# A change to a kernel

A Trainium2 kernel in raw Bass. Each change is traced through the code before it is run; then its result is given, and at the end why.

## The inputs

The reference program's inputs, by name, type and shape:

~~~text
x: float32 [4, 1024, 256]
ctx_1024: float32 [4, 154, 256]
g_xattn: float32 [1]
g_ffn: float32 [1]
L0_xattn_wq: float32 [16, 256, 16]
L0_xattn_bq: float32 [16, 16]
L0_xattn_wk: float32 [16, 256, 16]
L0_xattn_bk: float32 [16, 16]
L0_xattn_wv: float32 [16, 256, 16]
L0_xattn_bv: float32 [16, 16]
L0_xattn_wo: float32 [256, 256]
L0_xattn_bo: float32 [256]
L0_ffn_router_w: float32 [256, 16]
L0_ffn_expert_bias: float32 [16]
L0_ffn_shared_w1: float32 [1, 256, 1024]
L0_ffn_shared_w2: float32 [1, 256, 1024]
L0_ffn_shared_w3: float32 [1, 1024, 256]
L0_ffn_routed_w1: float32 [16, 256, 256]
L0_ffn_routed_w2: float32 [16, 256, 256]
L0_ffn_routed_w3: float32 [16, 256, 256]
~~~

## The kernel

This version passes the check below. Parts that the changes do not touch are left out, as marked.

~~~python
from contextlib import ExitStack
import concourse.bass as bass
from concourse import mybir
F32 = mybir.dt.float32
F32R = mybir.dt.float32r
I32 = mybir.dt.int32
U32 = mybir.dt.uint32
ALU = mybir.AluOpType
ACT = mybir.ActivationFunctionType
AX = mybir.AxisListType.X
P = 128
QUAD = 32
CHUNK_TILES = 4
CH = CHUNK_TILES * P
# ... lines 15 to 29 left out
PREV = {
    "PV3": (-1,), "PC3": (-1,), "OT3": (2.84,), "NM3": (-1,), "C1": (4.78,), "W0": (6.97,), "W1": (7.43,),
    "S2": (0.05, 0.17, 0.55, 0.84), "A2": (8.12,), "P2": (15.19,), "L2": (10.91, 11.09, 11.41, 11.87), "RO": (19.95,),
    "X0": (12.87,), "XX": (13.97,), "TO": (19.95,), "RT": (14.81,),
# ... lines 34 to 42 left out
LATER = {
    "PE": {},
    "ACT": {"C0": 31.91, "C1": 0.69, "L1": 1.38, "L2": 1.2, "PC": 5.13, "PC3": 1.24, "Q0": 0.8, "Q1": 0.76,
        "RT": 0.96, "ST": 1.27, "X0": 1.09, "XX": 0.79},
# ... lines 47 to 76 left out
def bank_of(q, kind):
    if kind in ("ST", "SA", "SE", "SF"):
        return "S"
    if kind in ("PV", "PV3", "VB"):
        return "PV"
    if q < 0 and kind in ("CT", "KB"):
        return "S"
    if q == -2 and kind == "Q1":
        return "S"
    if kind in ("W0", "W1", "Q0", "Q1", "RT"):
        return "M"
    if kind in ("CT", "KB", "N0", "N1", "X0", "XX", "C0", "C1", "MT"):
        return "T"
    return None
def bank_table(chunks, ring):
    table, last, turn = {}, {}, 0
    for q in range(-2, chunks + 1):
        for kind, u in step_events(q, chunks, "PE"):
            bank = bank_of(q, kind)
            if bank is None:
                continue
            at = 0
            if bank == "S":
                at, turn = turn % ring, turn + 1
            table[q, kind, u] = at, last.get((bank, at))
            last[bank, at] = q, kind, u
    return table
def flamingo_block(nc, x, ctx_in, g_xattn, g_ffn, wq, bq, wk, bk, wv, bv, wo, bo,
                   router_w, expert_bias, sw1, sw2, sw3, rw1, rw2, rw3, out):
    B, SQ, D = x.shape
# ... lines 107 to 115 left out
    NT, NCH = T // P, T // CH
# ... lines 117 to 119 left out
    KW = 2 * KP + HALF
# ... lines 121 to 123 left out
    SH = sw1.shape[2]
    HT = SH // P
# ... lines 126 to 141 left out
    TILES = (TOPK * T - E) // P + E
# ... lines 143 to 158 left out
    FIRST = 4
    act_at = KC * 2 * SH + HT * D
    LATE = E - 4 * KC * CH // (RH // P * D)
    h_done, silu_ready, prod_ready = sem("h_done"), sem("silu_ready"), sem("prod_ready")
# ... lines 163 to 172 left out
    tg = sbuf("tg", [P, 2])
    x_sb = sbuf("x_sb", [P, NT, D])
    x_chunks = x_sb[:].rearrange("p (c t) d -> p c t d", t=CHUNK_TILES)
    shared_w = sbuf("shared_w", [P, KC * 2 * SH + HT * D])
    s12 = shared_w[:, 0:KC * 2 * SH].rearrange("p (c u n) -> p c u n", c=KC, u=2)
    s3 = shared_w[:, KC * 2 * SH:].rearrange("p (m d) -> p m d", m=HT)
    with ExitStack() as st:
# ... lines 180 to 184 left out
        s12_hi = over("q_st0", 0, "s12_hi", [P, KC, 2, SH], F32R)
        s3_hi = over("q_st1", 0, "s3_hi", [P, HT, D], F32R)
        s12_lo = over("shared_w", 0, "s12_lo", [P, KC, 2, SH], F32R)
        s3_lo = over("shared_w", KC * 2 * SH, "s3_lo", [P, HT, D], F32R)
# ... lines 189 to 193 left out
        assert at + 5 * 2 * KP <= KC * 2 * SH + HT * D
# ... lines 195 to 217 left out
        ctxnT = sb("ctxnT", [P, KC, CH])
        xn2c = sb("xn2c", [P, 4, D])
# ... lines 220 to 225 left out
        xn2T = sb("xn2T", [P, KC, CH])
# ... lines 227 to 229 left out
        act_s, act_hi, act_lo = ([over("q_st0", act_at + (4 * part + i) * CH, f"{name}{i}", [P, CH], dt) for i in range(4)]
                                 for name, part, dt in (("act_s", 0, F32), ("act_hi", 1, F32R), ("act_lo", 0, F32R)))
        first_x, first_hi = place["q_st0"] + 4 * xT_at, place["q_st0"] + 4 * (xT_at + 2 * KC * CH)
        assert place["mT"] <= first_x and first_x + 4 * KC * CH <= place["xnT"]
        assert place["xnT"] <= first_hi and first_hi + 4 * KC * CH <= place["ql"]
        assert place["q_st1"] < place["q_st0"] + 4 * act_at and place["wq_sb"] == place["q_st0"] + 4 * (act_at + 4 * CH)
        zeros = sb("zeros", [P, D])
        no_home = sb("no_home", [P, TILES, 2], I32)
        bias_sb, iota_e = sb("bias_sb", [P, E]), sb("iota_e", [P, E])
        exp_neg, score, sel = (sb(n, [P, 4, E]) for n in ("exp_neg", "score", "sel"))
        best, best_at = sb("best", [P, 4, 8]), sb("best_at", [P, 4, 8], U32)
        best_f = sb("best_f", [P, 4, TOPK])
        gated = over("no_home", 0, "gated", [P, 4, TOPK, E])
        homes_cleared = sem("homes_cleared")
        T0, M, PV = ps("T0"), ps("M"), ps("PV")
        RING = 5
        S = [ps(f"S{i}") for i in range(RING)]
        banks = bank_table(NCH, RING)
# ... lines 248 to 253 stand in the diff
        slots_cleared = sem("slots_cleared")
        gates_loaded, tg_ready = sem("gates_loaded"), sem("tg_ready")
        ctx_loaded = sem("ctx_loaded")
        ctxT_done, ctxT_ready = sem("ctxT_done"), sem("ctxT_ready")
        kT_done, kf_ready, kf_padded = sem("kT_done"), sem("kf_ready"), sem("kf_padded")
        v_stored = sem("v_stored")
        kh_ready, kl_ready, k_stored = sem("kh_ready"), sem("kl_ready"), sem("k_stored")
        kst_loaded = [sem(f"kst_loaded{i}") for i in range(2)]
        v_done, v_kept = sem("v_done"), sem("v_kept")
        v_loaded = sem("v_loaded")
        x_loaded = [sem(f"x_loaded{i}") for i in range(3)]
        ln_step, rstd_ready, xn_ready = sem("ln_step"), sem("rstd_ready"), sem("xn_ready")
        xn_transposed, xnT_ready = sem("xn_transposed"), sem("xnT_ready")
# ... lines 267 to 277 left out
        wo_done, att_ready = sem("wo_done"), sem("att_ready")
# ... lines 279 to 281 left out
        xn2_transposed, xn2T_ready = sem("xn2_transposed"), sem("xn2T_ready")
# ... lines 283 to 301 left out
        def keys_of(p):
            first = p * KW
            if p < HALF_PAIRS:
                return first, first + 2 * P, slice(first, first + 2 * SK)
            return first + 2 * RP, first - HALF, slice(first + 2 * (KP - SK), first + 2 * KP)
        def group_pairs(g):
            return g, HALF_PAIRS + g
        with nc.Block() as block:
            @block.sync
            def _(sp):
                def load_projection(w_sb, w, done):
                    for kc in range(KC):
                        sp.dma_start(w_sb[:, kc], w[:, kc * P:(kc + 1) * P, :].rearrange("h p d -> p h d")
                                     ).then_inc(done, 16)
                def load_x(first, last, done):
                    sp.dma_start(x_chunks[:, first:last], x_t[:, first:last]).then_inc(done, 16)
# ... lines 318 to 353 left out
                def load_remaining_values(b):
                    after(sp, pv_done, 8 * b)
                    sp.wait_ge(v_stored, 16 * (b + 1))
                    for j in range(4):
                        at = HALF * (j // 2) + 2 * (RP - REM) * (j // 2) + j % 2
                        first = 8 * (j // 2) + j % 2
                        sp.dma_start(v_rem[at:at + 2 * REM - 1:2, :, QUAD * j:QUAD * j + HV],
                                     value_rows[b, :, first:first + 7:2, :]).then_inc(v_loaded, 16)
# ... lines 362 to 373 left out
                def step(q):
# ... lines 375 to 381 left out
                    for kind, u in step_events(q, NCH, "SP"):
# ... lines 383 to 401 left out
                        if kind == "RO":
                            sp.wait_ge(xn2_ready, q)
                            sp.dma_start(xn2_rows[:, chunk_tiles(r), :], xn2c[:]).then_inc(xn2_stored, 16)
                        if kind == "TO":
                            sp.wait_ge(xn2T_ready, 2 * q)
                            sp.dma_start(xn2T_cols[:, :, r * CH:(r + 1) * CH], xn2T[:]).then_inc(xn2T_stored, 16)
                        if kind == "ZS":
                            count = TILES // NCH // len(BACK["ZS"])
                            first = q * (TILES // NCH) + u * count
                            part = slice(first, first + count)
# ... lines 412 to 437 left out
            def _(pool):
# ... lines 439 to 444 left out
                def select(ap, pattern, base, mult):
                    const(g.affine_select(out=ap, in_=ap, compare_op=ALU.not_equal, fill=1.0, base=base,
                                          pattern=pattern, channel_multiplier=mult))
# ... lines 448 to 465 left out
                def route_step(r, u):
# ... lines 467 to 473 left out
                    if u == 8:
                        pool.wait_ge(homes_cleared, 16)
                        last = g.tensor_tensor(gated[:], hot[:, t], score[:].rearrange(
                            "p t (o e) -> p t o e", o=1).to_broadcast([P, 4, TOPK, E]), ALU.mult)
                    if u == 10:
                        last = g.tensor_tensor(gate[:, t, :], gate[:, t, :], tg[:, 1:2].rearrange(
                            "p (t k) -> p t k", t=1).to_broadcast([P, 4, TOPK]), ALU.mult)
# ... lines 481 to 486 left out
                def step(q):
                    n, e, r = q + 1, q + 2, q - 1
                    for kind, u in step_events(q, NCH, "POOL"):
                        if kind == "P1":
# ... lines 491 to 494 left out
                            g.tensor_tensor(nb[:], nm[:], rstd[:], ALU.mult).then_inc(rstd_ready, 1)
                        if kind == "P2":
# ... lines 497 to 500 left out
                            g.tensor_tensor(nb2[:], nm2[:], rstd2[:], ALU.mult).then_inc(rstd2_ready, 1)
# ... lines 502 to 515 left out
            def _(act):
# ... lines 517 to 519 left out
                for kc in range(KC):
                    act.dma_start(wk_sb[:, kc], wk[:, kc * P:(kc + 1) * P, :].rearrange("h p d -> p h d")
# ... lines 522 to 526 left out
                def keep_context(b):
                    act.wait_ge(ctxT_done, b + 1)
                    s.copy(ctxT[:, :, b, :], bank(min(b, 1) - 2, "CT", b)[:, 0:2 * SK].rearrange("p (c k) -> p c k", c=2)).then_inc(ctxT_ready, 1)
                def keep_keys(b):
                    keys_bank = bank(min(b, 1) - 2, "KB", b)
# ... lines 532 to 536 left out
                    for cols, keys in ((slice(RP, KP), slice(0, P)), (slice(RP - REM, RP), slice(P, SK))):
                        s.activation(kf[:, 1, cols], keys_bank[:, KP + keys.start:KP + keys.stop], ACT.Identity,
                                     bias=bk_sb[:, 1:2]).then_inc(kf_ready, 1)
                def keep_sums(q, g):
                    act.wait_ge(pv_done, 4 * q + g + 1)
                    after(act, o_done, 4 * q + g)
                    s.copy(oT[:], PV[:]).then_inc(oT_ready, 1)
                def high_weights(m):
                    if m == 0:
                        act.wait_ge(shared_w_loaded, 48)
                        act.wait_ge(st_done, 20 * (NCH - 1))
                    cols = slice(m * P, (m + 2) * P)
                    s.copy(s12_hi[:, :, :, cols], s12[:, :, :, cols]).then_inc(s12_hi_ready, 1)
                def high_down_weights(m):
                    act.wait_ge(st_done, 20 * NCH)
# ... lines 552 to 558 stand in the diff
                def step(q):
                    n, e, r = q + 1, q + 2, q - 1
                    if q == -1:
                        act.wait_ge(gates_loaded, 32)
                        s.activation(tg[:], gates[:], ACT.Tanh).then_inc(tg_ready, 1)
                    for kind, u in step_events(q, NCH, "ACT"):
                        if kind in ("C0", "C1"):
                            c = int(kind[1])
                            chunk = (q, r)[c]
                            act.wait_ge(ctxn_transposed, 2 * chunk + c + 1)
# ... lines 569 to 592 stand in the diff
                            after(act, q_done, 2 * e)
                            s.copy(xnT[:, c, :], T0[:]).then_inc(xnT_ready, 1)
                        if kind in ("Q0", "Q1"):
                            c = int(kind[1])
                            act.wait_ge(q_done, 2 * e + c + 1)
                            if e == 0 and c == 0:
                                act.wait_ge(wq_loaded, 16 * (KC + 1))
                            after(act, q_stored[c], 32 * e)
                            s.activation(qh[:, c, :], bank(q, kind)[:], ACT.Identity, bias=bq_sb[:, c:c + 1]).then_inc(qh_ready, 1)
                        if kind == "L1":
                            if u == 0:
                                act.wait_ge(rstd_ready, e + 1)
                                after(act, xn_transposed, 2 * e)
                            last = s.activation(xn[:, u, :], x_sb[:, e * CHUNK_TILES + u, :], ACT.Identity,
                                                bias=nb[:, u:u + 1], scale=rstd[:, u:u + 1])
                            if u == CHUNK_TILES - 1:
# ... lines 609 to 614 stand in the diff
                            if u == 0:
                                act.wait_ge(rstd2_ready, q)
                                after(act, xn2_transposed, 2 * r)
                                after(act, xn2_stored, 16 * r)
                            last = s.activation(xn2c[:, u, :], x_sb[:, r * CHUNK_TILES + u, :], ACT.Identity,
                                                bias=nb2[:, u:u + 1], scale=rstd2[:, u:u + 1])
                            if u == CHUNK_TILES - 1:
                                last.then_inc(xn2_ready, 1)
                                if r == NCH - 1:
                                    first_high(2)
                                    s.activation(warm_exp[:], tg[:], ACT.Exp)
                        if kind == "ST":
                            g, i = u // 5, u % 5
                            act.wait_ge(st_done, 20 * q + u + 1)
                            after(act, pv_done, 4 * q + g - 1)
                            s.activation(probs[:, g % 2, i, :], bank(q, "ST", u)[:], ACT.Exp, scale=SCALE).then_inc(probs_ready, 1)
                        if kind == "MT":
# ... lines 632 to 634 left out
                            s.activation(mT[:], T0[0:H, :], ACT.Copy, scale=-1.0).then_inc(mT_ready, 1)
# ... lines 636 to 645 left out
                        if q == NCH - 1 and kind == "ST" and u == 13:
                            act.wait_ge(xT_loaded[0], 16)
                            s.copy(xT_hi[0][:], xT[0][:]).then_inc(xT_hi_ready, 1)
# ... lines 649 to 651 left out
            def _(dve):
# ... lines 653 to 658 left out
                def split_keys(b):
# ... lines 660 to 662 left out
                    for i in range(2):
                        last = v.tensor_scalar(by_head[0][:, :, :, i], kf[:], head_mask[:, i:i + 1], None, ALU.mult)
                    last.then_inc(kh_ready, 1)
                    dve.wait_ge(kh_ready, b + 1)
                    for i in range(2):
                        last = v.scalar_tensor_tensor(by_head[1][:, :, :, i], kf[:], head_mask[:, i:i + 1],
                                                      by_head[0][:, :, :, i].bitcast(F32), ALU.mult, ALU.subtract)
# ... lines 670 to 683 left out
                def moments(q, st_, mv_, ve_, nm_, step_sem, ve_read):
# ... lines 685 to 690 left out
                    v.tensor_scalar(nm_[:], mv_[:, :, 0], -1.0, None, ALU.mult)
# ... lines 692 to 711 left out
                            hot[:, t], iota_e[:].rearrange("p (o u e) -> p o u e", o=1, u=1).to_broadcast(
                                [P, 4, TOPK, E]),
                            best_f[:].rearrange("p t (k o) -> p t k o", o=1).to_broadcast([P, 4, TOPK, E]), ALU.is_equal)
                    if u == 9:
                        last = v.reduce_sum(gate[:, t, :], gated[:], AX)
                    last.then_inc(route, 1)
                def low_weights(m):
                    dve.wait_ge(s12_hi_ready, m // 2 + 1)
                    w = (slice(None), slice(None), slice(None), slice(m * P, (m + 2) * P))
                    v.tensor_tensor(s12_lo[w], s12[w], s12_hi[w].bitcast(F32), ALU.subtract).then_inc(s12_lo_ready, 1)
                def low_down_weights():
                    for m in range(0, HT, 4):
                        dve.wait_ge(s3_hi_ready, m // 4 + 1)
                        v.tensor_tensor(s3_lo[:, m:m + 4, :], s3[:, m:m + 4, :], s3_hi[:, m:m + 4, :].bitcast(F32),
# ... lines 726 to 732 stand in the diff
                                    ).then_inc(act_ready, 1)
                def divide(q, g):
                    summed = PV[:].rearrange("p (t j d) -> p t j d", t=4, j=4)
                    dve.wait_ge(o_done, 4 * q + g + 1)
                    v.reciprocal(rden[:], summed[:, :, :, HD]).then_inc(rden_ready, 1)
                    dve.wait_ge(rden_ready, 4 * q + g + 1)
                    if g == 0:
                        after(dve, ctxn_transposed, 2 * q)
                    v.tensor_tensor(
                        ctxn[:, :, 4 * HD * g:4 * HD * (g + 1)].rearrange("p t (j d) -> p t j d", j=4),
                        summed[:, :, :, 0:HD],
                        rden[:].rearrange("p t (j o) -> p t j o", o=1).to_broadcast([P, 4, 4, HD]),
                        ALU.mult).then_inc(ctxn_ready, 1)
                def step(q):
                    n, e, r = q + 1, q + 2, q - 1
                    if q == 0:
                        dve.wait_ge(tg_ready, 1)
                        dve.wait_ge(rest_loaded, N_REST)
                        v.tensor_scalar(bo_sb[:], bo_sb[:], tg[:, 0:1], None, ALU.mult).then_inc(bo_ready, 1)
                    for kind, u in step_events(q, NCH, "DVE"):
                        if kind == "S1":
                            if u == 0:
                                dve.wait_ge(x_loaded[e % 3], 16 * (e // 3 + 1))
                            last = v.bn_stats(stats[:, u, :], row(e, u))
                            if u == CHUNK_TILES - 1:
                                last.then_inc(ln_step, 1)
                        if kind == "A1":
                            moments(e, stats, mv, ve, nm, ln_step, rstd_ready)
                        if kind in ("W0", "W1"):
                            c = int(kind[1])
                            if c == 0:
# ... lines 764 to 770 stand in the diff
                                dve.wait_ge(att_ready, 2 * r + u // 2 + 1)
                            last = v.bn_stats(stats2[:, u, :], row(r, u))
                            if u == CHUNK_TILES - 1:
                                last.then_inc(ln2_step, 1)
# ... lines 775 to 781 stand in the diff
                        if kind in ("Q0", "Q1"):
                            c = int(kind[1])
                            dve.wait_ge(qh_ready, 2 * e + c + 1)
                            v.scalar_tensor_tensor(ql[:, c, :], bank(q, kind)[:], bq_sb[:, c:c + 1], qh[:, c, :].bitcast(F32),
                                                   ALU.add, ALU.subtract).then_inc(ql_ready, 1)
                        if kind in ("SA", "SE", "SF"):
                            chunk, unit = max_event(q, kind, u)
                            t, p = max_unit(unit)
                            dve.wait_ge(sa_done, 32 * chunk + unit + 1)
                            if unit == 0:
                                after(dve, mT_done, chunk)
                            v.reduce_max(mx[:, t, :, p], bank(q, kind, u)[:, 0:2 * SK].rearrange(
# ... lines 794 to 810 stand in the diff
                            keep_values(u)
                        if q == NCH - 1 and kind == "ST" and u % 4 == 3 and u < 16:
                            low_weights(2 * (u // 4))
                        if q == NCH - 1 and kind == "ST" and u == 14:
                            dve.wait_ge(xT_hi_ready, 1)
                            v.tensor_tensor(xT_lo[0][:], xT[0][:], xT_hi[0][:].bitcast(F32), ALU.subtract
                                            ).then_inc(xT_ready, 1)
                for q in range(-2, NCH + 1):
                    step(q)
            @block.tensor
            def _(pe):
                mm, turn = nc.tensor.matmul, nc.tensor.transpose
                def bank_free(q, kind, u):
# ... lines 824 to 850 left out
                    if kind in ("W0", "W1"):
                        pe.wait_ge(att_ready, 2 * r + int(kind[1]) + 1)
                    if kind in ("X0", "XX"):
                        pe.wait_ge(xn2T_ready, 2 * r + (1 if kind == "X0" else 2))
                    if kind == "RT":
                        pe.wait_ge(logits_read, r + 1)
                def turn_context(b, into):
                    for c in range(KC):
                        turn(into[:, c * SK:c * SK + P], ctx_sb[:, 0, b, c * P:(c + 1) * P], ident[:])
                        last = turn(into[:, c * SK + P:(c + 1) * SK], ctx_sb[0:REM, 1, b, c * P:(c + 1) * P],
                                    ident[0:REM, 0:REM])
                    last.then_inc(ctxT_done, 1)
                def project_keys(b, into):
# ... lines 864 to 866 left out
                    for c in range(2):
                        for kc in range(KC):
                            last = mm(into[:, c * KP:c * KP + SK], wk_sb[:, kc, 8 * c:8 * c + 8, :].rearrange(
                                "p h d -> p (h d)"), ctxT[:, kc, b, :], start=kc == 0, stop=kc == KC - 1)
                        last.then_inc(kT_done, 1)
                def project_values(b):
# ... lines 873 to 875 left out
                    for r, keys in ((0, slice(0, P)), (1, slice(P, SK))):
                        for kc in range(KC):
                            last = mm(PV[0:keys.stop - keys.start, r * D:(r + 1) * D], ctxT[:, kc, b, keys],
                                      wv_sb[:, kc].rearrange("p h d -> p (h d)"), start=kc == 0, stop=kc == KC - 1)
                        last.then_inc(v_done, 1)
                def turn_chunk(into, src, c, done):
                    for t in range(CHUNK_TILES):
                        last = turn(into[:, t * P:(t + 1) * P], src[:, t, c * P:(c + 1) * P], ident[:])
                    last.then_inc(done, 1)
                def weigh_values(q, g):
# ... lines 886 to 890 left out
                    for j in range(4):
                        head = 8 * (j // 2) + 2 * g + j % 2
                        mm(PV[QUAD * j:QUAD * (j + 1), :], v_main[:, b, head, :], probs[:, g % 2, j, :],
                           start=True, stop=False)
                    mm(PV[:], v_rem[:, g, :], probs[:, g % 2, 4, :], start=False, stop=True
                       ).then_inc(pv_done, 1)
                def turn_sums(q, g):
                    pe.wait_ge(oT_ready, 4 * q + g + 1)
                    for t in range(CHUNK_TILES):
                        last = turn(PV[:, t * P:(t + 1) * P], oT[:, t * P:(t + 1) * P], ident[:])
                    last.then_inc(o_done, 1)
                def first_up(m):
                    if m == 0:
                        pe.wait_ge(xT_ready, 1)
                        pe.wait_ge(s12_lo_ready, HT // 2)
                    after(pe, prod_ready, m - 1)
# ... lines 907 to 913 stand in the diff
                    last.then_inc(h_done, 1)
                pe.wait_ge(consts_done, IDENT)
                pe.wait_ge(ctx_loaded, 32)
# ... lines 917 to 923 stand in the diff
                            turn_chunk(T0, ctxn, 0, ctxn_transposed)
                        if kind == "C1":
                            pe.wait_ge(ctxn_ready, 4 * r + 4)
                            turn_chunk(T0, ctxn, 1, ctxn_transposed)
                        if kind in ("W0", "W1"):
                            c = int(kind[1])
                            pe.wait_ge(ctxnT_ready, 2 * r + 2)
                            if c == 0 and r == 0:
# ... lines 932 to 938 stand in the diff
                                first_up(1)
                                first_up(2)
                        if kind == "X0":
# ... lines 942 to 948 stand in the diff
                                for kc in range(KC):
                                    last = mm(M[:, t * E:(t + 1) * E], xn2T[:, kc, t * P:(t + 1) * P], rw_sb[:, kc, :],
                                              start=kc == 0, stop=kc == KC - 1)
                            last.then_inc(lg_done, 1)
                            if r == NCH - 1:
                                first_up(3)
                        if kind == "N0":
                            pe.wait_ge(xn_ready, e + 1)
                            turn_chunk(T0, xn, 0, xn_transposed)
                        if kind == "N1":
                            turn_chunk(T0, xn, 1, xn_transposed)
                        if kind in ("Q0", "Q1"):
                            c = int(kind[1])
# ... lines 962 to 964 left out
                            for kc in range(KC):
                                last = mm(bank(q, kind)[:], wq_sb[:, kc, 8 * c:8 * c + 8, :].rearrange("p h d -> p (h d)"),
                                          xnT[:, kc, :], start=kc == 0, stop=kc == KC - 1)
                            last.then_inc(q_done, 1)
                        if kind == "MT":
                            pe.wait_ge(sa_read, 32 * (n + 1))
                            for t in range(CHUNK_TILES):
                                last = turn(T0[0:H, t * P:(t + 1) * P], mx[:, t].rearrange("p i c -> p (i c)"), ident[:])
                            last.then_inc(mT_done, 1)
                        if kind in ("SA", "SE", "SF"):
# ... lines 975 to 980 left out
                            mm(bank(q, kind, u)[:, 0:2 * SK], q_st[chunk % 3][0:ROWS, p, t * P:(t + 1) * P],
                               k_st[chunk // 2 % 2][0:ROWS, keys_of(p)[2]], start=True, stop=True).then_inc(sa_done, 1)
                        if kind == "ST":
                            g, i = u // 5, u % 5
                            keys = k_st[q // 2 % 2]
                            into = bank(q, "ST", u)[:]
# ... lines 987 to 989 left out
                            if i < 4:
                                p = group_pairs(g)[i // 2]
                                first = keys_of(p)[0] + i % 2
                                last = mm(into, keys[:, first:first + 2 * P - 1:2], q_st[q % 3][:, p, :],
                                          start=True, stop=True)
                            else:
                                for p in group_pairs(g):
                                    first = keys_of(p)[1]
                                    last = mm(into, keys[:, first:first + P], q_st[q % 3][:, p, :],
# ... lines 999 to 1010 left out
                        if kind == "CT":
                            turn_context(u, bank(q, kind, u))
                        if kind == "KB":
                            project_keys(u, bank(q, kind, u))
# ... lines 1015 to 1018 left out
    with ExitStack() as st:
# ... lines 1020 to 1028 left out
        shared_hi = sb("shared_hi", [P, KC * 2 * SH + HT * D])
# ... lines 1030 to 1037 left out
        assert place["shared_hi"] == place["shared_w"] + 4 * (KC * 2 * SH + HT * D)
        PRE = NCH - 2
        up_words, down_words = KC * 2 * SH // expert_words, HT * D // expert_words
# ... lines 1041 to 1048 left out
        before = sb("before", [P, P])
# ... lines 1050 to 1063 left out
        ys = [over("before", 0, "ys0", [P, D]), sb("ys1", [P, D])]
# ... lines 1065 to 1086 left out
        bank = [ps(f"bank{i}") for i in range(8)]
# ... lines 1088 to 1111 left out
        def run_tiles(eng, first, last, step, turn=TILE_TURNS):
            turns = (last - first) // turn
            with eng.Fori(0, turns) as j:
                for i in range(turn):
                    step(j * turn + first + i, (first + i) % 4)
            for t in range(first + turns * turn, last):
# ... lines 1118 to 1124 left out
        with nc.Block() as block:
            @block.sync
            def _(sp):
# ... lines 1128 to 1131 left out
                def load_w12(experts, done):
                    for kc in range(KC):
                        for u, w in enumerate((rw1, rw2)):
                            sp.dma_start(w12[:, experts, kc, u * RH:(u + 1) * RH],
                                         w[experts, kc * P:(kc + 1) * P, :].rearrange("e p n -> p e n")
# ... lines 1137 to 1149 left out
                for j in range(1, NCH // 2):
                    for i in range(2):
                        c = j * 2 + i
                        sp.wait_ge(h_done, HT * (c - 1))
# ... lines 1154 to 1159 left out
                sp.wait_ge(h_done, HT * (NCH - 1))
# ... lines 1161 to 1169 left out
                sp.wait_ge(h_done, NCH * HT)
# ... lines 1171 to 1255 left out
                run_tiles(pool, YS + 2, TILES, store_tile, 2 * YS)
            @block.scalar
            def _(act):
                s = nc.scalar
                s.activation(warm[:], tg[:], ACT.Silu)
                def high_xT(c, i):
                    act.wait_ge(xT_loaded[i], (c - i) * 8 + 16)
                    s.copy(xT_hi[i][:], xT[i][:]).then_inc(xT_hi_ready, 1)
                def keep_ranks():
                    act.wait_ge(ranks_done, 1)
                    s.copy(rank[:], bank[4][:].rearrange("p (t e) -> p t e", e=E)).then_inc(ranks_kept, 1)
                    s.copy(total[:], bank[5][:].rearrange("p (t e) -> p e t", e=E)).then_inc(ranks_kept, 1)
                def high_w12(e):
# ... lines 1269 to 1281 stand in the diff
                            high_xT(c + 1, 1 - i)
                        if isinstance(c, int) and c == NCH - 1 and m >= HT - PRE:
                            if m == HT - PRE:
                                act.wait_ge(w12_loaded, 16 * 2 * KC)
                                act.wait_ge(base_stored, 16 * PRE)
                            high_w12(m - (HT - PRE))
                run_chunks(act, shared)
                act.wait_ge(last_stored, 16)
                high_w12(NCH - 2)
                act.wait_ge(h_done, NCH * HT)
                act.wait_ge(w12_late_loaded, 16 * 2 * KC)
                for e in split_order[NCH - 1:]:
                    if e == up_words + NCH:
                        act.wait_ge(act_used, NCH * HT)
# ... lines 1296 to 1300 left out
                def turn_in(t, i):
# ... lines 1302 to 1305 left out
                    s.copy(xsT_hi[i][:], bank[i][:, 0:D].rearrange("p (c k) -> p c k", c=KC)).then_inc(xsT_hi_ready, 1)
                def silu(t, i):
                    act.wait_ge(up_done, t + 1)
                    after(act, hid_turned, t - 1)
                    s.activation(hid[i][:], bank[2 + i][:, 0:RH], ACT.Silu).then_inc(sil_ready, 1)
# ... lines 1311 to 1323 left out
            def _(dve):
# ... lines 1325 to 1338 left out
                def count_tiles():
# ... lines 1340 to 1347 left out
                    then(v.scalar_tensor_tensor(shift_e[:], pad_e[:], float(P), shift_e[:], ALU.mult, ALU.add))
# ... lines 1349 to 1352 left out
                def pick_slots():
                    for k in range(TOPK):
                        then(v.tensor_tensor(total[:].rearrange("p e t -> p (e t)").rearrange("p (t e) -> p t e", e=E),
                                             hot[:, :, k, :], tmp[:], ALU.mult))
# ... lines 1357 to 1359 left out
                def tiles_experts():
                    then(v.tensor_tensor(tile_cmp[:], end_e[0:1, :].rearrange("p (o e) -> p o e", o=1).to_broadcast(
                        [1, TILES, E]), iota_t[:].rearrange("p (t o) -> p t o", o=1).to_broadcast([1, TILES, E]), ALU.is_le))
                    then(v.reduce_sum(tile_f[:], tile_cmp[:], AX))
                    then(v.tensor_scalar(tile_e[:], tile_f[:], float(E - 1), None, ALU.min))
                    then(v.tensor_tensor(same[:, 1:TILES], tile_f[:, 1:TILES], tile_f[:, 0:TILES - 1], ALU.is_equal))
                    v.scalar_tensor_tensor(tile_wait[:, 1:TILES], same[:, 1:TILES], -16.0, landed[:, YS:YS + TILES - 1],
                                           ALU.mult, ALU.add).then_inc(tiles_ready, 1)
                    dve.wait_ge(tiles_ready, 1)
                    then(v.tensor_scalar(same[:], iota_t[:], end_e[0:1, E - 1:E], None, ALU.is_lt))
                    then(v.reduce_sum(tile_f[:, 0:YS], same[:].rearrange("p (n i) -> p i n", i=YS), AX))
                    v.tensor_scalar(all_landed[:], tile_f[:, 0:YS], 16.0, 16.0, ALU.mult, ALU.add).then_inc(tiles_ready, 1)
                dve.wait_ge(iotas_done, IOTAS)
                def low_xT(c, i):
                    dve.wait_ge(xT_hi_ready, c + 1)
# ... lines 1375 to 1384 stand in the diff
                                        ).then_inc(act_ready, 1)
                        if m == (5 if first else 3) and not (isinstance(c, int) and c == NCH - 1):
                            low_xT(c + 1, 1 - i)
                        if m == 1 and not first:
                            add_outputs(c - 1)
                        if isinstance(c, int) and c == NCH - 1 and m >= HT - PRE:
                            low_w12(m - (HT - PRE))
                        if first:
                            if m == 4:
                                dve.wait_ge(ranks_kept, 2)
                                count_tokens()
                            elif m == 5:
                                count_tiles()
                            elif m == 6:
                                place_tokens()
                            elif m == 7:
# ... lines 1401 to 1408 left out
                def add_outputs(c):
                    dve.wait_ge(act_used, c * HT + HT)
                    for t in range(CHUNK_TILES):
                        row = x_sb[:, bass.ds(c * CHUNK_TILES + t, 1), :].rearrange("p o d -> p (o d)")
                        last = v.scalar_tensor_tensor(row, bank[4 + t][:, 0:D], tg[:, 1:2], row, ALU.mult, ALU.add)
# ... lines 1414 to 1425 left out
                def low_xs(t, i):
                    dve.wait_ge(xsT_hi_ready, t + 1)
                    v.tensor_tensor(xsT_lo[i][:], bank[i][:, 0:D].rearrange("p (c k) -> p c k", c=KC),
                                    xsT_hi[i][:].bitcast(F32), ALU.subtract).then_inc(xsT_ready, 1)
                def hidden(t, i):
                    dve.wait_ge(sil_ready, t + 1)
                    v.tensor_tensor(hid[i][:], hid[i][:], bank[2 + i][:, RH:2 * RH], ALU.mult).then_inc(hid_ready, 1)
                def turn_hidden(t, i):
                    dve.wait_ge(hid_turned, t + 1)
                    after(dve, down_done, t - 1)
                    v.tensor_copy(hidT[i][:], bank[4 + i][:, 0:RH].rearrange("p (c k) -> p c k", c=NR)
                                  ).then_inc(hidT_ready, 1)
                def outputs(t, i):
# ... lines 1439 to 1445 left out
                    v.tensor_scalar(ys[i][:], bank[6 + i % 2][:, 0:D], gates_in[:, bass.ds(t, 1), 1], None, ALU.mult
# ... lines 1447 to 1475 left out
            def _(pe):
                mm, turn = nc.tensor.matmul, nc.tensor.transpose
                def rank_tokens():
                    pe.wait_ge(iotas_done, IOTAS)
                    mm(bank[4][:], before[:], hots[:].rearrange("p t e -> p (t e)"), start=True, stop=True)
                    mm(bank[5][:], ones[:], hots[:].rearrange("p t e -> p (t e)"), start=True, stop=True
                       ).then_inc(ranks_done, 1)
                def three_passes(out_, lhs_hi, lhs_lo, rhs_hi, rhs_lo, start, stop):
                    mm(out_, lhs_hi, rhs_hi, start=start, stop=False)
                    mm(out_, lhs_hi, rhs_lo, start=False, stop=False)
                    return mm(out_, lhs_lo, rhs_hi, start=False, stop=stop)
                def up_shared(c, i, m):
                    after(pe, prod_ready, c * HT + m - 1)
                    cols = slice(m * P, (m + 1) * P)
                    for u in range(2):
                        for kc in range(KC):
                            last = three_passes(bank[2 * u + m % 2][:], s12_hi[:, kc, u, cols],
                                                s12_lo[:, kc, u, cols], xT_hi[i][:, kc, :], xT_lo[i][:, kc, :],
                                                kc == 0, kc == KC - 1)
                    last.then_inc(h_done, 1)
                def shared(c, i):
                    pe.wait_ge(xT_ready, c + 1)
                    if isinstance(c, int) and c == 0:
                        up_shared(0, 0, FIRST)
                        rank_tokens()
                        for m in range(FIRST + 1, HT):
                            up_shared(0, 0, m)
                            for u in range(2 * (m - FIRST - 1), 2 * (m - FIRST)):
                                down_shared(0, u)
                        return
                    for m in range(HT):
# ... lines 1507 to 1509 left out
                        else:
                            down_shared(c - 1, HT - 2 + m)
                def down_shared(c, m):
                    pe.wait_ge(act_ready, c * HT + m + 1)
# ... lines 1514 to 1516 left out
                    elif m == 0:
                        pe.wait_ge(y_added, c)
                    for t in range(CHUNK_TILES):
                        rows_ = slice(t * P, (t + 1) * P)
                        last = three_passes(bank[4 + t][:, 0:D], act_hi[m % 4][:, rows_], act_lo[m % 4][:, rows_],
                                            s3_hi[:, m, :], s3_lo[:, m, :], m == 0, m == HT - 1)
                    last.then_inc(act_used, 1)
                run_chunks(pe, shared)
                down_shared(NCH - 1, HT - 2)
                down_shared(NCH - 1, HT - 1)
# ... lines 1527 to 1529 left out
                def turn_in(t, i):
                    pe.wait_ge(xs_loaded[i], (t - i) * 8 + 16)
                    after(pe, xsT_ready, t - 1)
                    for kc in range(KC):
                        last = turn(bank[i][:, kc * P:(kc + 1) * P], xs[i][:, kc * P:(kc + 1) * P], ident[:])
                    last.then_inc(xs_turned, 1)
                def up(t, i, e):
                    pe.wait_ge(xsT_ready, t + 1)
                    after(pe, hid_ready, t - 1)
                    for kc in range(KC):
                        hi, lo = (w[:, bass.ds(e, 1), kc, :].rearrange("p o n -> p (o n)") for w in (w12_hi, w12_lo))
                        last = three_passes(bank[2 + i][:], xsT_hi[i][:, kc, :], xsT_lo[i][:, kc, :], hi, lo,
                                            kc == 0, kc == KC - 1)
                    last.then_inc(up_done, 1)
                def turn_hidden(t, i):
                    pe.wait_ge(hid_ready, t + 1)
                    after(pe, hidT_ready, t - 1)
                    for r in range(NR):
                        last = turn(bank[4 + i][:, r * P:(r + 1) * P], hid[i][:, r * P:(r + 1) * P], ident[:])
                    last.then_inc(hid_turned, 1)
                def down(t, i, e):
                    pe.wait_ge(hidT_ready, t + 1)
                    after(pe, ys_ready, t - 1)
                    for r in range(NR):
                        last = mm(bank[6 + i][:, 0:D], hidT[i][:, r, :],
# ... lines 1555 to 1613 left out
~~~

## The check

Each version is built for the chip and then run in the instruction-level simulator with its race detector on. The run must end, and the outputs must be finite and agree with the reference within bounds. A version can fail by a data race, a semaphore race, a deadlock, NaN or inf, wrong values, a read of memory that it has not written, or a refusal by the build. The simulator fills memory that was never written with NaN and refuses most reads of bytes that still belong to an earlier tile.

## Change 1, to the kernel above

~~~diff
--- before.py
+++ after.py
@@ -248,6 +248,10 @@
         def bank(q, kind, u=0):
             name = bank_of(q, kind)
             return S[banks[q, kind, u][0]] if name == "S" else {"T": T0, "M": M, "PV": PV}[name]
+        def out_bank(r, c):
+            return S[0] if r == NCH - 1 and c == 1 else M
+        def turn_bank(r, c):
+            return S[0] if r == NCH - 1 and c == 1 else T0
         consts_done = sem("consts_done")
         wq_loaded, wk_loaded, wv_loaded = sem("wq_loaded"), sem("wk_loaded"), sem("wv_loaded")
         rest_loaded, ones_loaded = sem("rest_loaded"), sem("ones_loaded")
@@ -552,7 +556,7 @@
                     s.copy(s3_hi[:, m:m + 4, :], s3[:, m:m + 4, :]).then_inc(s3_hi_ready, 1)
                 def first_silu(m):
                     act.wait_ge(h_done, m + 1)
-                    s.activation(act_s[m][:], S[1 + m % 2][:], ACT.Silu).then_inc(silu_ready, 1)
+                    s.activation(act_s[m][:], S[1 + 2 * (m % 2)][:], ACT.Silu).then_inc(silu_ready, 1)
                 def first_high(m):
                     act.wait_ge(prod_ready, m + 1)
                     s.copy(act_hi[m][:], act_s[m][:]).then_inc(act_hi_ready, 1)
@@ -569,24 +573,20 @@
                             after(act, wo_done, 2 * chunk)
                             s.copy(ctxnT[:, c, :], T0[:]).then_inc(ctxnT_ready, 1)
                             if kind == "C1" and r == NCH - 1:
+                                first_silu(0)
                                 high_down_weights(0)
-                                first_silu(0)
-                                first_high(0)
                                 high_down_weights(4)
                         if kind in ("X0", "XX"):
                             c = int(kind == "XX")
                             act.wait_ge(xn2_transposed, 2 * r + c + 1)
                             after(act, lg_done, r)
                             after(act, xn2T_stored, 16 * r)
-                            s.copy(xn2T[:, c, :], T0[:]).then_inc(xn2T_ready, 1)
+                            s.copy(xn2T[:, c, :], turn_bank(r, c)[:]).then_inc(xn2T_ready, 1)
                         if kind == "RT":
                             act.wait_ge(lg_done, q)
                             after(act, route, ROUTE * r)
                             s.activation(exp_neg[:], M[:, 0:4 * E].rearrange("p (t e) -> p t e", t=4), ACT.Exp,
                                          scale=-1.0).then_inc(logits_read, 1)
-                            if r == NCH - 1:
-                                first_silu(3)
-                                first_high(3)
                         if kind in ("N0", "N1"):
                             c = int(kind[1])
                             act.wait_ge(xn_transposed, 2 * e + c + 1)
@@ -609,6 +609,7 @@
                                 last.then_inc(xn_ready, 1)
                         if kind == "L2":
                             if u == 0 and r == NCH - 1:
+                                first_high(0)
                                 first_silu(1)
                                 first_high(1)
                                 first_silu(2)
@@ -726,7 +727,7 @@
                                         ALU.subtract)
                 def first_product(m):
                     dve.wait_ge(silu_ready, m + 1)
-                    v.tensor_tensor(act_s[m][:], act_s[m][:], S[3 + m % 2][:], ALU.mult).then_inc(prod_ready, 1)
+                    v.tensor_tensor(act_s[m][:], act_s[m][:], S[2 + 2 * (m % 2)][:], ALU.mult).then_inc(prod_ready, 1)
                 def first_low(m):
                     dve.wait_ge(act_hi_ready, m + 1)
                     v.tensor_tensor(act_lo[m][:], act_s[m][:], act_hi[m][:].bitcast(F32), ALU.subtract
@@ -764,7 +765,7 @@
                                 dve.wait_ge(x_biased, q)
                             dve.wait_ge(wo_done, 2 * r + c + 1)
                             two = x_sb[:, bass.ds(r * CHUNK_TILES + 2 * c, 2), :]
-                            v.scalar_tensor_tensor(two, M[:].rearrange("p (t d) -> p t d", t=2), tg[:, 0:1],
+                            v.scalar_tensor_tensor(two, out_bank(r, c)[:].rearrange("p (t d) -> p t d", t=2), tg[:, 0:1],
                                                    two, ALU.mult, ALU.add).then_inc(att_ready, 1)
                         if kind == "S2":
                             if u % 2 == 0:
@@ -775,7 +776,7 @@
                         if kind == "A2":
                             moments(r, stats2, mv2, ve2, nm2, ln2_step, rstd2_ready)
                             if r == NCH - 1:
-                                for m in (1, 2):
+                                for m in range(FIRST - 1):
                                     first_product(m)
                                     first_low(m)
                                 low_down_weights()
@@ -794,17 +795,10 @@
                                 "p (k i) -> p i k", i=2), AX).then_inc(sa_read, 1)
                         if kind == "RD" and u in DVE_ROUTE:
                             route_step(r, u)
-                            if r == NCH - 1 and u == 6:
-                                first_product(3)
-                            if r == NCH - 1 and u == 9:
-                                first_low(3)
                         if kind == "NM":
                             divide(q, u)
                         if kind == "NM3":
                             divide(r, GROUPS - 1)
-                            if r == NCH - 1:
-                                first_product(0)
-                                first_low(0)
                         if kind == "KS":
                             split_keys(u)
                         if kind == "VB":
@@ -907,7 +901,7 @@
                     cols = slice(m * P, (m + 1) * P)
                     for u in range(2):
                         for kc in range(KC):
-                            into, hi, lo = S[1 + 2 * u + m % 2][:], s12_hi[:, kc, u, cols], s12_lo[:, kc, u, cols]
+                            into, hi, lo = S[1 + u + 2 * (m % 2)][:], s12_hi[:, kc, u, cols], s12_lo[:, kc, u, cols]
                             mm(into, hi, xT_hi[0][:, kc, :], start=kc == 0, stop=False)
                             mm(into, hi, xT_lo[0][:, kc, :], start=False, stop=False)
                             last = mm(into, lo, xT_hi[0][:, kc, :], start=False, stop=kc == KC - 1)
@@ -917,7 +911,9 @@
                 def step(q):
                     n, e, r = q + 1, q + 2, q - 1
                     for kind, u in step_events(q, NCH, "PE"):
-                        if bank_of(q, kind):
+                        if kind == "XX" and r == NCH - 1:
+                            pe.wait_ge(att_ready, 2 * NCH)
+                        elif bank_of(q, kind) and not (kind == "W1" and r == NCH - 1):
                             bank_free(q, kind, u)
                         if kind == "C0":
                             pe.wait_ge(ctxn_ready, 4 * q + 2)
@@ -932,7 +928,7 @@
                                 pe.wait_ge(rest_loaded, N_REST)
                             for t in (2 * c, 2 * c + 1):
                                 for kc in range(KC):
-                                    last = mm(M[:, (t % 2) * D:(t % 2 + 1) * D], ctxnT[:, kc, t * P:(t + 1) * P],
+                                    last = mm(out_bank(r, c)[:, (t % 2) * D:(t % 2 + 1) * D], ctxnT[:, kc, t * P:(t + 1) * P],
                                               wo_sb[:, kc, :], start=kc == 0, stop=kc == KC - 1)
                             last.then_inc(wo_done, 1)
                             if r == NCH - 1 and c == 1:
@@ -942,7 +938,7 @@
                             pe.wait_ge(xn2_ready, q)
                             turn_chunk(T0, xn2c, 0, xn2_transposed)
                         if kind == "XX":
-                            turn_chunk(T0, xn2c, 1, xn2_transposed)
+                            turn_chunk(turn_bank(r, 1), xn2c, 1, xn2_transposed)
                         if kind == "RT":
                             pe.wait_ge(xn2T_ready, 2 * r + 2)
                             for t in range(CHUNK_TILES):
@@ -1269,13 +1265,14 @@
                     s.copy(w12_hi[:, e], w12[:, e]).then_inc(w12_hi_ready, 1)
                 def shared(c, i):
                     first = isinstance(c, int) and c == 0
-                    for m in range(FIRST if first else 0, HT):
+                    for m in range(FIRST - 1 if first else 0, HT):
                         n = c * HT + m
                         if first and m == FIRST:
                             keep_ranks()
                         act.wait_ge(h_done, n + 1)
                         after(act, act_used, n - 3)
-                        s.activation(act_s[m % 4][:], bank[m % 2][:], ACT.Silu).then_inc(silu_ready, 1)
+                        s.activation(act_s[m % 4][:], bank[6 if first and m < FIRST else m % 2][:], ACT.Silu
+                                     ).then_inc(silu_ready, 1)
                         act.wait_ge(prod_ready, n + 1)
                         s.copy(act_hi[m % 4][:], act_s[m % 4][:]).then_inc(act_hi_ready, 1)
                         if m == (5 if first else 3) and not (isinstance(c, int) and c == NCH - 1):
@@ -1375,10 +1372,10 @@
                     v.tensor_tensor(xT_lo[i][:], xT[i][:], xT_hi[i][:].bitcast(F32), ALU.subtract).then_inc(xT_ready, 1)
                 def shared(c, i):
                     first = isinstance(c, int) and c == 0
-                    for m in range(FIRST if first else 0, HT):
+                    for m in range(FIRST - 1 if first else 0, HT):
                         n = c * HT + m
                         dve.wait_ge(silu_ready, n + 1)
-                        v.tensor_tensor(act_s[m % 4][:], act_s[m % 4][:], bank[2 + m % 2][:], ALU.mult
+                        v.tensor_tensor(act_s[m % 4][:], act_s[m % 4][:], bank[7 if first and m < FIRST else 2 + m % 2][:], ALU.mult
                                         ).then_inc(prod_ready, 1)
                         dve.wait_ge(act_hi_ready, n + 1)
                         v.tensor_tensor(act_lo[m % 4][:], act_s[m % 4][:], act_hi[m % 4][:].bitcast(F32), ALU.subtract
~~~

### Trace

**Step 1. The diff, hunk by hunk.**
- `out_bank`, `turn_bank`: S[0] replaces M or T0 for r = NCH-1, c = 1.
- `first_silu`: reads S[1 + 2*(m%2)].
- ACT C1: `first_silu(0)` moves ahead of `high_down_weights(0)`, and `first_high(0)` leaves.
- ACT X0/XX reads `turn_bank`. ACT RT loses silu and high 3. L2 gains `first_high(0)`.
- `first_product` reads S[2 + 2*(m%2)].
- DVE W0/W1 reads `out_bank`. A2 now runs m = 0, 1, 2. RD loses product and low 3, and NM3 loses product and low 0.
- `first_up` writes S[1 + u + 2*(m%2)].
- PE: the last W1 skips `bank_free`, the last XX waits `att_ready` 2*NCH, and their outputs go to S[0].
- Second block, ACT and DVE: m starts at 3, with m = 3 read from bank[6] and bank[7].

**Step 2. Do the new S indices agree across the engines?** PE writes m=0: S1, S2; m=1: S3, S4; m=2: S1, S2; m=3: S3, S4. Silu reads S1, S3, S1, and the product reads S2, S4, S2. These are the u=0 and u=1 halves. For reuse, `after(pe, prod_ready, m - 1)` gives 1 for m=2 and 2 for m=3. Product 0 follows silu 0 through `silu_ready`, so both readers of S1/S2 are finished before m=2. The same holds for S3/S4 at m=3.

**Step 3. Is S[0] free when the last W1 writes it?** The removed `bank_free` carried one wait, that W0's result in M had been read (`att_ready` 2r+1). M is not written by this W1. S[0]'s last ring tenant is an ST unit of step NCH-1, read by ACT's Exp. W1 waits `ctxnT_ready` 2r+2, raised by ACT's C1 copy in step NCH, behind every ST activation on that queue. The Trainium skill states that the ScalarE queue is strict FIFO. The increment is attached to the copy itself, whose source is C1's turn of ctxn. ctxn comes from the quotients of `PV`, which depend on `probs` of all groups. The data chain also orders every Exp before W1: ST exp, PV3, `oT`, `o_done`, divide, `ctxn_ready` 4r+4, C1, copy. S[0] is free by that chain.

**Step 4. S[0] afterwards.** DVE waits `wo_done` 2r+2, reads S[0] and raises `att_ready` to 2*NCH. The last XX waits exactly that before it turns into S[0]. ACT waits `xn2_transposed` 2r+2 and reads `turn_bank(r, 1)`, which is S[0]. XX no longer waits for X0's copy out of T0, and it does not touch T0. Its source `xn2c` was covered by X0's `xn2_ready` wait. RT then writes M: `bank_table` still lists W1 as M's last user, so `bank_free` waits `att_ready` 2r+2, which covers the DVE read of W0 too.

**Step 5. Does `first_silu(0)` run too early against q_st?** It writes `act_s[0]` over the q_st area before the `st_done` 20*NCH wait in `high_down_weights`. ACT already executed `act.wait_ge(st_done, 20 * q + u + 1)` with q = NCH-1, u = 19, which is 20*NCH. That instruction is earlier on the same queue, so the moved line loses nothing. The call of `first_up(0)` is in left-out lines, but C1's ctxnT increment comes before the silu wait, so W0 and W1 are not held by it. The bank pair of `first_up(0)` changed from S1/S3 to S1/S2. All five ring banks hold late ST units, so its guard rests on that unseen placement just as S3 did, and nothing printed contradicts it.

**Step 6. Can the moved pieces deadlock?** PE: C1, W0, W1, `first_up(1)` (wait 0), `first_up(2)` (prod 1), X0, XX, RT, `first_up(3)` (prod 2). DVE: W0, S2 units 0 and 1, W1, S2 units 2 and 3, moments, product 0, low 0, product 1, low 1, product 2, low 2, `low_down_weights`. The moments need `att_ready`, whose matmuls stand ahead of `first_up(2)`. ACT: C1 copy, silu 0, high down 0 and 4, high 0, silu 1, high 1, silu 2, L2 passes, high 2.
- Product 0 needs silu 0, which needs h_done 1.
- Low 0 needs high 0, which needs prod 1.
- Silu 1 needs h_done 2, from `first_up(1)`.
- High 1 needs product 1, which follows low 0.
- Silu 2 needs h_done 3, from `first_up(2)`, which needs prod 1.
- Low 2 needs high 2, which follows L2; L2 needs `rstd2_ready`, computed from the moments ahead of product 0.

Every wait points backwards, so no cycle forms.

**Step 7. Unit 3 across the blocks.** `first_up(3)` leaves values in S3 and S4. T0, M, PV, S0..S4 make eight one-bank tensors in that order, hence physical 0..7, so S3 is 6 and S4 is 7. The second block takes `bank0`..`bank7`. Thus bank[6] holds u=0, as silu wants, and bank[7] u=1, as the product wants. ACT waits `h_done` 4, which `first_up(3)` supplies, so the bytes are written. They are read under another tensor's name; the second block's down matmuls already consume `act_hi` and `act_lo` contents made in the first block. The exact name binding is left out, but the bytes are written.

**Step 8. Who overwrites banks 6 and 7 first?** PE runs `up_shared(0, 0, 4)` into banks 0 and 2, then `rank_tokens` into 4 and 5. Those were S1/S2, whose last tenant m=2 is released by product 2; m=4's wait is prod 3. Next `up_shared(0, 0, 5)` waits `prod_ready` 4 and writes banks 1 and 3. Only then does `down_shared(0, 0)` start bank[4 + t], banks 4 to 7. Prod 4 is product 3 itself, the reader of bank 7, and silu 3 on bank 6 precedes it.

**Step 9. Counts and progress in the second block.** For m=3, n=3: h_done 4, `after(act, act_used, 0)`, silu_ready to 4, prod_ready to 4, act_hi_ready to 4, act_ready to 4. The first block leaves three of each, so the next trip, n=4, wants 5 as before. `keep_ranks` stays at m == FIRST, after unit 3. Unit 3 needs nothing from PE in this block, so PE's prod 4 wait is met. On DVE, m=3 matches neither m == 5 nor the visible `first` branches 4 to 7; lines after the m == 7 branch are left out. The last trip m=7 is unchanged.

**Step 10. Operand legality.** The changed product takes `act_s` from SBUF and one PSUM tensor. The W read takes one PSUM tensor and x from SBUF. Each matmul group stays in one 2 KiB bank, and S[0] carries two halves of D columns as M did. Groups run one after another, so a `start` clears no open sum. TensorE writing S0 while DVE reads M, or S3/S4 while ACT reads S1, meets no shared bank.

**Step 11. Weighing.** The riskiest new access is the second block's read of banks 6 and 7 against `down_shared(0, 0)`. It is closed by `after(pe, prod_ready, c * HT + m - 1)`, with value 4 at m = 5. Next is W1 into S[0] without `bank_free`, closed by `pe.wait_ge(ctxnT_ready, 2 * r + 2)`. The remaining risk lies in left-out lines, chiefly the placement of `first_up(0)`. The forecast is that the version passes.

Verdict before the run: it passes the check (chance of passing: 82 in 100).

### Result

The version read memory that it had not written, or went out of bounds.

~~~text
RuntimeError: Attempt to read data for psum tensor bank6 (id: 15) accessed memory that's potentially conflicting with
  - S3 (line 183, 
~~~

## Why change 1 failed

Another version passed the same check. Against the failing version:

~~~diff
--- before.py
+++ after.py
@@ -1271,7 +1271,7 @@
                             keep_ranks()
                         act.wait_ge(h_done, n + 1)
                         after(act, act_used, n - 3)
-                        s.activation(act_s[m % 4][:], bank[6 if first and m < FIRST else m % 2][:], ACT.Silu
+                        s.activation(act_s[m % 4][:], (S[3] if first and m < FIRST else bank[m % 2])[:], ACT.Silu
                                      ).then_inc(silu_ready, 1)
                         act.wait_ge(prod_ready, n + 1)
                         s.copy(act_hi[m % 4][:], act_s[m % 4][:]).then_inc(act_hi_ready, 1)
@@ -1375,7 +1375,7 @@
                     for m in range(FIRST - 1 if first else 0, HT):
                         n = c * HT + m
                         dve.wait_ge(silu_ready, n + 1)
-                        v.tensor_tensor(act_s[m % 4][:], act_s[m % 4][:], bank[7 if first and m < FIRST else 2 + m % 2][:], ALU.mult
+                        v.tensor_tensor(act_s[m % 4][:], act_s[m % 4][:], (S[4] if first and m < FIRST else bank[2 + m % 2])[:], ALU.mult
                                         ).then_inc(prod_ready, 1)
                         dve.wait_ge(act_hi_ready, n + 1)
                         v.tensor_tensor(act_lo[m % 4][:], act_s[m % 4][:], act_hi[m % 4][:].bitcast(F32), ALU.subtract
~~~

In the second block the new ACT line reads `bank[6 if first and m < FIRST else m % 2][:]` at m = 3. `first_up(3)` wrote that result in the first block through `S[1 + u + 2 * (m % 2)]`, so the u = 0 half belongs to `S3`. With the allocation T0, M, PV, S0 to S4, S3 occupies index 6, so `bank6` covers the same bytes. Nothing writes `bank6` before this read; its first writer is `down_shared(0, 0)`, which comes later. The message names `bank6` and its conflict with `S3`. The deciding rule is the check's: most reads of bytes that still belong to an earlier tile are refused, and this is one of them.

The DVE read of `bank[7]` has the same fault against `S4`; it was not reached. The repair reads `S[3]` and `S[4]`, the tensors that were written. Address, bytes and waits stay the same, so it satisfies the checker's ownership rule rather than changing what the machine does.

On a chip the old read would likely return the right values: the Trainium skill's PSUM page says nothing resets PSUM data within a process, the address is the same, and `h_done` 4 and `prod_ready` 4 order producer, readers and the next writer. This was not run on a chip.

The passing kernel started at `FIRST`, so the Silu and product reads of `bank` followed writes by `up_shared` under the same name.

The trace in hindsight. Step 7 went wrong. It worked out that S3 is index 6 and S4 index 7, and noted "They are read under another tensor's name", then closed with "but the bytes are written". It assumed that written bytes suffice under any name. The check printed with the kernel also "refuses most reads of bytes that still belong to an earlier tile", which decides the case.

Its support was also weak. The down matmuls use `act_hi` and `act_lo`, and no printed line makes new tensors of those names in the second block. By contrast `bank = [ps(f"bank{i}") for i in range(8)]` plainly makes new ones. Comparing the writer's `S[...]` with the reader's `bank[...]` was enough.

Step 11 then ranked ordering against `down_shared(0, 0)` as the main risk of that read, and `prod_ready` does close it. The ownership question was dropped from the ranking. Its other main worry, the placement of `first_up(0)`, played no part in the reported failure. The order and count arguments of steps 2, 4, 8 and 9 stand on recount.

To carry over. When a change carries a PSUM result from one allocation scope into the next, compare the tensor handle of the writer with that of the reader. For most reads in this simulator, equal addresses and correct semaphores do not make it acceptable to read through a newly allocated, never written tensor.
